# A change to a kernel

A Trainium2 kernel in raw Bass. Each change is traced through the code before it is run; then its result is given, and at the end why.

## The inputs

From the reference program:

~~~python
kernel_name = 'mk_flamingo_gated_d1_seqx_r4_e6a9f2'
~~~

The reference program's inputs, by name, type and shape:

~~~text
x: float32 [4, 512, 256]
ctx_1024: float32 [4, 1024, 256]
g_xattn: float32 [1]
g_ffn: float32 [1]
L0_xattn_cos: float32 [1024, 32]
L0_xattn_sin: float32 [1024, 32]
L0_xattn_ln_lat_g: float32 [256]
L0_xattn_ln_lat_b: float32 [256]
L0_xattn_ln_ctx_g: float32 [256]
L0_xattn_ln_ctx_b: float32 [256]
L0_xattn_Wq: float32 [256, 1024]
L0_xattn_Wkv: float32 [256, 2048]
L0_xattn_Wo: float32 [1024, 256]
L0_xattn_bo: float32 [256]
L0_ffn_w1: float32 [4, 256, 1024]
L0_ffn_b1: float32 [4, 1024]
L0_ffn_w2: float32 [4, 1024, 256]
L0_ffn_b2: float32 [4, 256]
L0_ffn_wr: float32 [256, 4]
L0_ffn_br: float32 [4]
~~~

## The kernel

This version passes the check below. Parts that the changes do not touch are left out, as marked.

~~~python
from contextlib import ExitStack
import concourse.bass as bass
from concourse import mybir
ALU = mybir.AluOpType
ACT = mybir.ActivationFunctionType
F32 = mybir.dt.float32
F32R = mybir.dt.float32r
EPS = 1e-5
CLIP = 11.0
EXP_LOW, EXP_HIGH = 1.6701700790245659e-05, 59874.14171519782
def flamingo_kernel(nc, x, ctx_in, g_xattn, g_ffn, cos, sin, lat_g, lat_b, ctx_g, ctx_b, w_q, w_kv, w_o, b_o,
                    w_1, b_1, w_2, b_2, w_r, b_r, out):
    P = 128
    B, N, D = x.shape
    S = ctx_in.shape[1]
    INNER = w_q.shape[1]
    HALF = cos.shape[1]
    DH = 2 * HALF
    E, _, HID = w_1.shape
    KT = D // P
    UNITS = INNER // (4 * DH)
    UW = 4 * DH
    ST = S // P
    NT = N // P
# ... lines 25 to 28 left out
    MT = HID // P
    EARLY = (B - 1) * NT
    TS = 256
    TOKENS = B * N
    JOBS = (2 * TOKENS) // TS + E - 1
    FULL = (2 * EARLY * P) // TS - E + 1
    OPEN = FULL + E
# ... lines 36 to 41 stand in the diff
            return stack.enter_context(nc.sbuf_tensor(name, [P] + shape, dt))
        def ps(name, width):
            return stack.enter_context(nc.psum_tensor(name, [P, width], F32))
        def sem(name):
            return stack.enter_context(nc.semaphore(name))
        w2all = sb("w2all", [E * 2 * MT * D], F32R)
# ... lines 48 to 51 left out
        lat_t = acts[:, 4 * S:4 * S + 4 * N].rearrange("p (l k n) -> p l k n", l=2, k=KT)
        o_sp = acts[:, 4 * S + 4 * N:].rearrange("p (l q n) -> p l q n", l=2, q=2)
        x_k = acts[:, 4 * S:4 * S + 4 * N].rearrange("p (t l k n) -> p t l k n", t=2, l=2, k=KT)
        q_hid = sb("q_hid", [8 * N], F32R)
        q_sp = q_hid[:, 0:4 * N].rearrange("p (r l n) -> p r l n", r=2, l=2)
        hid_sp = q_hid[:, 0:4 * N].rearrange("p (r l n) -> p r l n", r=4, l=2)
# ... lines 58 to 62 left out
        pall = prob[:].rearrange("p a h n -> p (a h n)")
        wkv_raw = pall.rearrange("p (u k w n) -> p u k w n", u=4, k=KT, w=2)
        acc = sb("acc", [2, 2 * N])
        xacc = sb("xacc", [B * NT, D])
# ... lines 67 to 70 left out
        rows = sb("rows", [4, REC])
        more = sb("more", [4, REC])
# ... lines 73 to 94 left out
        sel = sb("sel", [4, 2, 2])
        target = sb("target", [4, 2], mybir.dt.int32)
        r_keep = sb("r_keep", [48])
# ... lines 98 to 131 left out
        f_neg = f_stats[:, 40:40 + 2 * NT]
        f_mv = f_stats[:, 96:128].rearrange("p (t c) -> p t c", c=2)
        f_rs = f_stats[:, 128:160].rearrange("p (a t) -> p a t", a=2)
# ... lines 135 to 140 stand in the diff
        temp = lat_r[:].rearrange("p t d -> p (t d)")
        blank = temp[:, 760:760 + REC]
        r_counts = temp[:, 0:96]
# ... lines 144 to 165 left out
        y_all = [lat_r[:], acc[:, 0, :].rearrange("p (t d) -> p t d", t=NT), more[:, :, 0:D]]
# ... lines 167 to 170 left out
        mi = ps("mi", N)
        hb = [kv[:], sc[0][:, 0:N], sc[0][:, N:2 * N], pv[:]]
        yb = [sc[1][:, 0:N], sc[1][:, N:2 * N]]
        xs_d = nc.dram_tensor("slots_x", [JOBS * TS, REC], F32)
        ys_d = nc.dram_tensor("tokens_y", [2 * TOKENS, D], F32)
# ... lines 176 to 186 left out
        const2 = sem("const2")
# ... lines 188 to 239 left out
        slots_clear = sem("slots_clear")
# ... lines 241 to 249 left out
        s_tr = sem("s_tr")
        s_high = sem("s_high")
        s_ready = sem("s_ready")
# ... lines 253 to 259 stand in the diff
        cs_out = sem("cs_out")
        y_took = sem("y_took")
        z_took = sem("z_took")
        ld_b2 = sem("ld_b2")
        ld_c = [sem("ld_c0"), sem("ld_c1")]
# ... lines 265 to 270 stand in the diff
        f_ldw = [sem("f_ldw0"), sem("f_ldw1")]
        f_stat = sem("f_stat")
        f_agg = sem("f_agg")
# ... lines 274 to 287 left out
        w_low = sem("w_low")
# ... lines 289 to 293 left out
        h_mm = sem("h_mm")
# ... lines 295 to 298 left out
        y_mm = sem("y_mm")
        fin = sem("fin")
# ... lines 301 to 309 left out
        QH = N // 2
# ... lines 311 to 314 left out
        def wait(eng, semaphore, count):
            if count > 0:
                eng.wait_ge(semaphore, count)
# ... lines 318 to 333 left out
        def piece_raw(piece):
            i = RAW_OF[piece]
            spare = more[:].rearrange("p t d -> p (t d)")[:, 0:1024]
# ... lines 337 to 339 left out
        def piece_of(piece, part):
            if piece < KT:
                return w1_of(0, piece, part)
            at = (piece - KT) * 2048 + part * 1024
# ... lines 344 to 349 stand in the diff
            if part == 0:
                return q_hid[:, 4 * N + k * 1024:4 * N + (k + 1) * 1024]
            return (wq[:].rearrange("p l k n -> p (l k n)"), acts[:, 4 * S + 4 * N:4 * S + 4 * N + 1024])[k]
        def w2_of(e, m, part):
            return w2all[:, bass.ds(e * 4096 + (m // 4 * 2 + part) * 1024 + m % 4 * D, D)]
# ... lines 355 to 366 left out
        def raw_of(job, k):
            if job == 1:
                return wraw[:, k * 1024:(k + 1) * 1024]
            at = (job % 2 * KT + k) * 1024
# ... lines 371 to 393 left out
        def _(sp):
            def bcast(v):
                return v.rearrange("(a n) -> a n", a=1).to_broadcast([P, v.shape[0]])
            def load_ctx(b, t):
                wait(sp, c_tr, tile_no(b, t) - 3)
# ... lines 399 to 405 left out
            def load_wo(b, u, last):
# ... lines 407 to 410 left out
                for g in range(4):
                    half, h = g // 2, g % 2
                    at = h * DH + half * 32
                    sp.dma_start(w_raw[g * 32:(g + 1) * 32], w_o[u * UW:(u + 1) * UW, :].rearrange("(q p) n -> p q n", p=P)
                                 [at:at + 32]).then_inc(ld_wo, 16)
# ... lines 416 to 419 left out
            def before():
# ... lines 421 to 427 left out
                sp.dma_start(xacc[:, 0:NT, :], x[0].rearrange("(a p) d -> p a d", p=P)).then_inc(ld_x[0], 16)
# ... lines 429 to 441 left out
                for t in range(1, B):
                    sp.dma_start(xacc[:, t * NT:(t + 1) * NT, :], x[t].rearrange("(a p) d -> p a d", p=P)).then_inc(ld_x[1], 16)
            def step(b, u, s, last):
# ... lines 445 to 452 left out
                    load_ctx(b + 1, i - LOAD)
                if last and i == STEPS:
# ... lines 455 to 460 stand in the diff
                if last and u == UNITS - 1:
                    for piece in LOADS_AT[s]:
                        load_piece(piece, expert[0])
# ... lines 464 to 467 left out
            expert = [None]
            def load_piece(piece, e):
# ... lines 470 to 483 left out
                else:
                    src = w_2[(piece - KT) // 2].rearrange("(h m p) n -> h p m n", h=2, p=P)[(piece - KT) % 2]
                    sp.dma_start(piece_raw(piece).rearrange("p (m n) -> p m n", n=D), src).then_inc(ld_p[i], 16)
            def load_slots(k):
# ... lines 488 to 492 left out
                wait(sp, s_tr, k - 1)
                wait(sp, chosen, k - 1)
                sp.dma_start(x_slots[:, k % 2], xs_d[k * TS:(k + 1) * TS, :].rearrange("(i p) d -> p i d", p=P)
                             ).then_inc(ld_slot[k % 2], 16)
            def load_weights(job):
# ... lines 498 to 504 left out
                else:
                    sp.wait_ge(w_low, job - 2)
                at = job % 2 * KT * 1024
# ... lines 508 to 510 left out
            def load_constant(n):
                if n == 0:
                    sp.wait_ge(p_low, PIECES)
                wait(sp, c_took, 2 * (n - 1))
# ... lines 515 to 517 left out
            def load_tokens(n):
                b, r = n // 2, n % 2
                if n == 0:
                    sp.wait_ge(cs_mm, 1)
                    sp.wait_ge(y_done[0], 32 * ((DONE + 1) // 2))
                    sp.wait_ge(y_done[1], 32 * (DONE // 2))
# ... lines 524 to 535 stand in the diff
            sp.dma_start(b2_rows, b_2[:]).then_inc(ld_b2, 16)
            load_constant(0)
            load_constant(1)
# ... lines 539 to 543 left out
                if 6 <= k < 13:
                    load_constant(2 * (k - 5))
                    load_constant(2 * (k - 5) + 1)
# ... lines 547 to 558 stand in the diff
        def _(pool):
            g = nc.gpsimd
            def ctx_scale(b, t):
# ... lines 562 to 565 left out
            def lat_scale(b):
# ... lines 567 to 570 left out
                def chain(ins):
                    n[0] = n[0] + 1
                    ins.then_inc(l_ch, 1)
                    pool.wait_ge(l_ch, n[0])
# ... lines 575 to 580 left out
                g.tensor_tensor(e1, e2, r, ALU.mult).then_inc(l_scale, 1)
            def wq_low(b, u):
                pool.wait_ge(wq_high, b * UNITS + u + 1)
                g.tensor_tensor(wq[:, 1], w_raw[:], wq[:, 0].bitcast(F32), ALU.subtract).then_inc(wq_ready, 1)
            def wo_low(b, u):
                pool.wait_ge(wo_high, b * UNITS + u + 1)
                g.tensor_tensor(wo[:, 1], w_raw[:], wo[:, 0].bitcast(F32), ALU.subtract).then_inc(wo_ready, 1)
            def rotate(b, u, t):
# ... lines 589 to 591 left out
                wait(pool, rot, n)
                g.tensor_tensor(rot_s[:].rearrange("p (h a c) -> p h a c", h=4, a=2), kh[:, :, ::-1, :],
                                sinb[:, t].unsqueeze(1).to_broadcast([P, 4, 2, HALF]), ALU.mult).then_inc(rot2, 1)
# ... lines 595 to 602 left out
            def rows_scale(lo, hi):
                pool.wait_ge(f_kept, hi // NT)
                n = hi - lo
                g.tensor_tensor(f_rs[:, 0, lo:hi], f_mv[:, lo:hi, 1], eps[:, 0:1].to_broadcast([P, n]), ALU.add).then_inc(f_eps, 1)
                pool.wait_ge(f_eps, 1 if lo == 0 else 2)
                g.tensor_tensor(f_rs[:, 1, lo:hi], f_rs[:, 0, lo:hi], mhalf[:, 0:1].to_broadcast([P, n]),
                                ALU.pow).then_inc(f_rstd, 1)
                if lo == 0:
                    pool.wait_ge(f_rstd, 1)
                    g.tensor_tensor(f_neg, f_mv[:, 0:hi, 0], f_rs[:, 1, 0:hi], ALU.mult).then_inc(neg_mean, 1)
                    pool.wait_ge(neg_mean, 1)
                    g.tensor_scalar(f_neg, f_neg, -1.0, None, ALU.mult).then_inc(neg_mean, 1)
            def scatter(n):
# ... lines 616 to 622 stand in the diff
                    pool.wait_ge(rows_out, NT)
                if n == 16:
                    pool.wait_ge(rec_out, 3)
# ... lines 626 to 629 left out
            def scatter_late(n):
                j, r = EARLY + n // 2, n % 2
                if n == 0:
                    pool.wait_ge(r_routed, 2)
                    pool.wait_ge(rec_out, 4)
                g.indirect_dma_start(xs_d[:], bass.IndirectOffsetOnAxis(ap=route[:, r, j:j + 1], axis=0),
                                     scatter_row(j), None,
# ... lines 637 to 642 stand in the diff
                                         bounds_check=2 * TOKENS - 1, oob_is_err=False).then_inc(y_done[k % 2], 16)
            def w1_low(job, chunk):
                k, cols = chunk // 2, slice(chunk % 2 * 512, (chunk % 2 + 1) * 512)
# ... lines 646 to 650 left out
                low = g.tensor_tensor(w1_of(job, k, 1)[:, cols], raw_of(job, k)[:, cols],
                                      w1_of(job, k, 0)[:, cols].bitcast(F32), ALU.subtract)
                if chunk == 3:
                    low.then_inc(w_low, 1)
            def before():
# ... lines 656 to 659 left out
                g.memset(more[:], 0.0).then_inc(f_norm, NT)
# ... lines 661 to 663 left out
                g.affine_select(out=ident[:], in_=ident[:], compare_op=ALU.not_equal, fill=1.0, base=0,
                                pattern=[[-1, P]], channel_multiplier=1).then_inc(const, 1)
                g.affine_select(out=tri[:], in_=ones[:], compare_op=ALU.is_gt, fill=0.0, base=0,
                                pattern=[[1, P]], channel_multiplier=-1).then_inc(const2, 1)
                g.iota(index[:], pattern=[[1, 24]], base=0, channel_multiplier=0,
                       allow_small_or_imprecise_dtypes=True).then_inc(const2, 1)
                g.iota(spans[:], pattern=[[TS, 6]], base=TS, channel_multiplier=0,
                       allow_small_or_imprecise_dtypes=True).then_inc(const2, 1)
                g.iota(token[:], pattern=[[P, B * NT]], base=-FAR, channel_multiplier=1,
                       allow_small_or_imprecise_dtypes=True).then_inc(const2, 1)
                g.iota(below[:], pattern=[[1, E + 1], [-1, E]], base=0, channel_multiplier=0,
                       allow_small_or_imprecise_dtypes=True).then_inc(const2, 1)
                pool.wait_ge(const2, 5)
                g.tensor_scalar(below[:], below[:], 0.0, None, ALU.is_gt).then_inc(const2, 1)
# ... lines 678 to 688 left out
            def step(b, u, s, last):
# ... lines 690 to 708 left out
                if last and i == STEPS:
                    pool.wait_ge(l_tr, 2 * B)
                    g.memset(blank, 0.0).then_inc(zeroed, 1)
# ... lines 712 to 714 left out
            for job in range(1, JOBS):
                for chunk in range(4):
                    w1_low(job, chunk)
                for n in range(*LATE_SCATTERS.get(job, (0, 0))):
                    scatter_late(n)
                if job == 2:
# ... lines 721 to 728 stand in the diff
            def bcast(v):
                return v.rearrange("(a n) -> a n", a=1).to_broadcast([P, v.shape[0]])
            def k_split(b, u, t):
                act.wait_ge(k_tr, kv_no(b, u, t) + 1)
                a.activation(k_part(u, t, 0), tr[:, 0:UW].rearrange("p (j s) -> p j s", j=2), ACT.Copy).then_inc(k_out, 1)
            def kv_evac(b, u, t):
                act.wait_ge(kv_ready, kv_no(b, u, t) + 1)
                wait(act, rot2, kv_no(b, u, t))
                bank = kv_bank(b, u, t)
                a.activation(k_raw[:], bank[:, 0:UW], ACT.Copy).then_inc(kraw_out, 1)
                a.activation(val[:, u % 2, t, :], bank[:, UW:2 * UW], ACT.Copy).then_inc(kv_out, 1)
            def ctx_affine(b, t, bank, high=True):
                act.wait_ge(c_tr, tile_no(b, t) + 1)
                wait(act, c_ready, tile_no(b, t))
                for dst in ((ctx_t[:, 0, :, t * P:(t + 1) * P], c_aff) if high else (c_aff,)):
                    for k in range(KT):
                        last = a.activation(dst[:, k, :], bank[:, k * P:(k + 1) * P], ACT.Identity,
                                            scale=affine[:, 2, k:k + 1], bias=affine[:, 3, k:k + 1])
                last.then_inc(c_affd, 1)
            def lat_affine(b, hf, bank):
                act.wait_ge(l_tr, b * 2 + hf + 1)
                wait(act, l_ready, b * 2 + hf)
                if hf == 0 and b:
                    act.wait_ge(f_lmm, 2 * b + 1)
                for dst in (lat_t[:, 0, :, hf * QH:(hf + 1) * QH], l_aff):
                    for k in range(KT):
                        last = a.activation(dst[:, k, :], bank[:, k * QH:(k + 1) * QH], ACT.Identity,
                                            scale=affine[:, 0, k:k + 1], bias=affine[:, 1, k:k + 1])
                last.then_inc(l_affd, 1)
            def o_round(b, p):
                act.wait_ge(o_norm, pair_no(b, p) + 1)
                a.activation(o_sp[:, 0, p % 2, :], recip[:], ACT.Copy).then_inc(o_high, 1)
# ... lines 761 to 766 left out
            def wq_round(b, u):
                act.wait_ge(ld_wq, (b * UNITS + u + 1) * 16)
                a.activation(wq[:, 0], w_raw[:], ACT.Copy).then_inc(wq_high, 1)
            def wo_round(b, u):
                act.wait_ge(ld_wo, (b * UNITS + u + 1) * 64)
                a.activation(wo[:, 0], w_raw[:], ACT.Copy).then_inc(wo_high, 1)
            def q_round(b, p):
                act.wait_ge(q_mm, pair_no(b, p) + 1)
                a.activation(q_sp[:, p % 2, 0, :], mi[:], ACT.Copy).then_inc(q_high, 1)
# ... lines 776 to 830 left out
            def step(b, u, s, last):
# ... lines 832 to 859 left out
                if last and i == R_RANK + 1:
                    act.wait_ge(f_diff, 1)
                    a.activation(f_tmp[:, 0:EARLY, :], f_logit[:, 0:EARLY, :], ACT.Exp).then_inc(f_exp, 1)
# ... lines 863 to 873 left out
            def gelu(n):
                job, m = n // MT, n % MT
                act.wait_ge(h_mm, n + 1)
                h = hidden_bank(n)[:, 0:TS]
                a.activation(h, h, ACT.Gelu, bias=b1k[:, n:n + 1]).then_inc(h_act, 1)
                if m in ACT_HIGHS:
                    act.wait_ge(h_act, n + 1)
                    wait(act, y_mm, n - 3)
                    a.activation(hid_sp[:, n % 4, 0, 0:TS], h, ACT.Identity, bias=ngbk[:, n:n + 1]).then_inc(h_higha, 1)
            def bias_gelu(lo, hi, part):
# ... lines 884 to 886 left out
                a.activation(ngbk[:, lo:hi], gbk[:, lo:hi], ACT.Copy, scale=-1.0).then_inc(ngbk_done, 1)
# ... lines 888 to 890 left out
            for n in range(JOBS * MT):
# ... lines 892 to 903 left out
                if job == LATE_RANK - 1 and m == 6:
                    x_out(B, 0, tr[:], 0)
                    x_out(B, 1, mi[:], 1)
                if job == LATE_RANK and m == 6:
                    act.wait_ge(f_diff, 2)
# ... lines 909 to 922 stand in the diff
            v = nc.vector
            def ctx_stats(b, t):
                dve.wait_ge(ld_ctx[t % 4], b * (16 * ST // 4) + 16 * (t // 4 + 1))
                v.bn_stats(c_bn[:, t % 4, :], rows[:, t % 4, 0:D]).then_inc(c_st, 1)
            def ctx_aggregate(b, t):
                v.bn_aggr(c_mv[:, t % 4, :], c_bn[:, t % 4, :]).then_inc(c_ag, 1)
            def ctx_norm(b, t):
                dve.wait_ge(c_rstd, tile_no(b, t) + 1)
                v.tensor_scalar(rows[:, t % 4, 0:D], rows[:, t % 4, 0:D], c_mv[:, t % 4, 0:1], c_rs[:, t % 4, 1:2],
                                ALU.subtract, ALU.mult).then_inc(c_norm, 1)
            def ctx_low(b, t):
                dve.wait_ge(c_affd, tile_no(b, t) + 1)
                v.tensor_tensor(ctx_t[:, 1, :, t * P:(t + 1) * P], c_aff[:], ctx_t[:, 0, :, t * P:(t + 1) * P].bitcast(F32),
                                ALU.subtract).then_inc(c_ready, 1)
            def ctx_split(t):
# ... lines 938 to 940 left out
                v.tensor_tensor(ctx_t[:, 1, :, t * P:(t + 1) * P], c_aff[:], ctx_t[:, 0, :, t * P:(t + 1) * P].bitcast(F32),
                                ALU.subtract).then_inc(c_ready, 1)
            def k_low(b, u, t):
                dve.wait_ge(k_out, kv_no(b, u, t) + 1)
                v.tensor_tensor(k_part(u, t, 1), tr[:, 0:UW].rearrange("p (j s) -> p j s", j=2),
                                k_part(u, t, 0).bitcast(F32), ALU.subtract).then_inc(k_ready, 1)
            def lat_stats(b, t):
                first = b == 0
                dve.wait_ge(ld_x[0 if first else 1], 16 if first else 16 * (B - 1))
                row = xacc[:, b * NT + t, :]
                v.bn_stats(l_bn[:, t, :], row).then_inc(l_st, 1)
            def lat_aggregate(b, t):
                v.bn_aggr(l_mv[:, t, :], l_bn[:, t, :]).then_inc(l_ag, 1)
            def lat_norm(b, t):
                dve.wait_ge(l_scale, b + 1)
                row = xacc[:, b * NT + t, :]
                v.tensor_scalar(lat_r[:, t, :], row, l_mv[:, t, 0:1], l_rs[:, 0, t:t + 1],
                                ALU.subtract, ALU.mult).then_inc(l_norm, 1)
            def lat_low(b, hf):
                dve.wait_ge(l_affd, b * 2 + hf + 1)
                sl = slice(hf * QH, (hf + 1) * QH)
                v.tensor_tensor(lat_t[:, 1, :, sl], l_aff[:], lat_t[:, 0, :, sl].bitcast(F32),
                                ALU.subtract).then_inc(l_ready, 1)
# ... lines 964 to 1015 left out
            def residual(b, u, hf, bank=mi):
                dve.wait_ge(wo_mm, (b * UNITS + u) * 2 + hf + 1)
                dst = xacc[:, b * NT + 2 * hf:b * NT + 2 * hf + 2, :]
# ... lines 1019 to 1157 left out
            def rows_bias(j, first):
                if first == 0:
                    dve.wait_ge(ld_bo, 16)
                row = row_at(xacc, j)
# ... lines 1162 to 1166 left out
            def rows_keep(b):
                dve.wait_ge(f_agg, b * NT + NT)
                dst = f_mv[:, b * NT:(b + 1) * NT, :]
# ... lines 1170 to 1182 left out
            def logits(b, hf):
                dve.wait_ge(f_lmm, 2 * b + hf + 2)
                at = b * NT + 2 * hf
# ... lines 1186 to 1192 left out
            def chain(ins):
                n_chain[0] += 1
                ins.then_inc(f_chain, 1)
                dve.wait_ge(f_chain, n_chain[0])
# ... lines 1197 to 1232 left out
            def take_counts():
                dve.wait_ge(r_count, 1)
                v.tensor_copy(r_counts, tr[:, UW:UW + 2 * EARLY * E]).then_inc(r_read, 1)
# ... lines 1236 to 1251 left out
            def route_slots():
# ... lines 1253 to 1260 left out
                v.tensor_copy(route[:, :, 0:EARLY], r_slot[:, :, 0:EARLY]).then_inc(r_routed, 1)
# ... lines 1262 to 1272 left out
            def tile_biases(lo, hi):
                K = hi - lo
                held = r_owner[:, lo:hi]
                v.tensor_tensor(mine[:, lo:hi, :], held.unsqueeze(2).to_broadcast([P, K, E]),
                                index[:, 0:E].unsqueeze(1).to_broadcast([P, K, E]), ALU.is_equal).then_inc(mine_out, 1)
                b1e = b1t[:].rearrange("p (e m) -> p e m", e=E)
                for e in range(E):
                    ins = v.scalar_tensor_tensor(r_bias[:, e, 0:K], held.unsqueeze(2).to_broadcast([P, K, MT]), float(e),
                                                 b1e[:, e].unsqueeze(1).to_broadcast([P, K, MT]), ALU.is_equal, ALU.mult)
                chain(ins)
                v.tensor_reduce(b1k[:, lo * MT:hi * MT].rearrange("p (k m) -> p k m", m=MT),
# ... lines 1284 to 1290 stand in the diff
                chain(v.tensor_copy(r_counts[:, 0:2 * NT * E], mi[:, 2 * P:2 * P + 2 * NT * E]))
                totals = r_counts[:, NT * E:2 * NT * E].rearrange("p (t e) -> p e t", e=E)
                chain(v.tensor_reduce(r_num, totals, mybir.AxisListType.X, ALU.add))
                chain(v.tensor_tensor(r_num, r_num, r_rem, ALU.add))
                chain(v.tensor_tensor(r_over[:, :, 0:2], r_num.unsqueeze(2).to_broadcast([P, E, 2]),
                                      spans[:, 0:2].unsqueeze(1).to_broadcast([P, E, 2]), ALU.is_gt))
                chain(v.tensor_reduce(r_tiles, r_over[:, :, 0:2], mybir.AxisListType.X, ALU.add))
                chain(v.tensor_tensor(r_prod[:, 0:E], below[:, 0:E], r_tiles.unsqueeze(1).to_broadcast([P, E, E]), ALU.mult))
# ... lines 1299 to 1304 left out
            def late_places():
                place = r_counts[:, 0:NT * E].rearrange("p (t e) -> p t e", e=E)
                at, fit = r_pos[:, 0:NT], r_fit[:, 0:NT]
# ... lines 1308 to 1314 left out
            def late_slots():
                places(r_pos[:, 0:NT], f_rank[:, EARLY:, :], NT)
                v.tensor_copy(route[:, :, EARLY:], r_slot[:, :, 0:NT]).then_inc(r_routed, 1)
# ... lines 1318 to 1324 left out
            def piece_low(piece):
                dve.wait_ge(p_high, piece + 1)
                v.tensor_tensor(piece_of(piece, 1), piece_raw(piece), piece_of(piece, 0).bitcast(F32),
                                ALU.subtract).then_inc(p_low, 1)
            def slots_low(k):
                dve.wait_ge(s_high, k + 1)
                v.tensor_tensor(x_k[:, k % 2, 1], slot_bank(k)[:].rearrange("p (k n) -> p k n", k=KT), x_k[:, k % 2, 0].bitcast(F32),
                                ALU.subtract).then_inc(s_ready, 1)
# ... lines 1333 to 1345 left out
            def constant(n):
# ... lines 1347 to 1351 left out
                for i in range(2):
                    src, c = w2_st[:, n % 2, i], gb[:, e * MT + 2 * q + i:e * MT + 2 * q + i + 1]
                    if n == i == 0:
                        v.tensor_scalar(c_part, src, c, None, ALU.mult).then_inc(c_took, 1)
                    else:
                        dve.wait_ge(c_took, 2 * n + i)
                        v.scalar_tensor_tensor(c_part, src, c, c_part, ALU.mult, ALU.add).then_inc(c_took, 1)
            def constant_sum():
                dve.wait_ge(cs_mm, 1)
                v.tensor_scalar(csum, mi[:, 0:D], fgate, None, ALU.mult).then_inc(cs_out, 1)
                dve.wait_ge(cs_out, 1)
            def finish(t):
                dst = xacc[:, t * NT:(t + 1) * NT, :]
                v.tensor_tensor(dst, dst, csum.unsqueeze(1).to_broadcast([P, NT, D]), ALU.add).then_inc(fin, 1)
            def hidden(n):
                dve.wait_ge(h_act, n + 1)
                wait(dve, y_mm, n - 3)
                m = n % MT
                src, dst, c = hidden_bank(n)[:, 0:TS], hid_sp[:, n % 4], gbk[:, n:n + 1]
                if m in ACT_HIGHS:
                    dve.wait_ge(h_higha, n // MT * len(ACT_HIGHS) + ACT_HIGHS.index(m) + 1)
                else:
                    v.tensor_scalar(dst[:, 0, 0:TS], src, c, None, ALU.subtract).then_inc(h_high, 1)
                    own = [q for q in range(MT) if q not in ACT_HIGHS]
                    dve.wait_ge(h_high, n // MT * len(own) + own.index(m) + 1)
                v.scalar_tensor_tensor(dst[:, 1, 0:TS], src, c, dst[:, 0, 0:TS].bitcast(F32),
                                       ALU.subtract, ALU.subtract).then_inc(h_ready, 1)
            def copy_slots(k):
                dve.wait_ge(y_mm, (k + 1) * MT)
                wait(dve, y_done[k % 2], 32 * (k // 2))
                for i in range(2):
                    last = v.tensor_scalar(y_st[:, k % 2, i], yb[k % 2][:, i * D:(i + 1) * D], sel[:, k % 4, i, 0:1], None,
                                           ALU.mult)
                last.then_inc(y_copied, 1)
            def add_tokens(n):
                b = n // 2
                dve.wait_ge(ld_y[n % 3], 16 * (n // 3 + 1))
                dve.wait_ge(fin, B)
# ... lines 1390 to 1401 stand in the diff
                job, m = n // MT, n % MT
                if n == OPEN * MT:
                    dve.wait_ge(gbk_done, 2)
# ... lines 1405 to 1408 left out
                    normalise(B - 1, PAIRS - 1)
                if n == 2:
                    o_low(B - 1, PAIRS - 1)
# ... lines 1412 to 1423 stand in the diff
                        rows_stats(EARLY + t, t)
                if job == 1 and m == 0:
# ... lines 1426 to 1429 left out
                if job == 1 and m in (6, 7):
                    late_norm(EARLY + 2 * (m - 6))
# ... lines 1432 to 1438 left out
                if job == LATE_RANK + 1:
# ... lines 1440 to 1443 left out
                    if m == 6:
                        last_gates(EARLY, B * NT)
                    if m == 7:
                        late_slots()
                        records(EARLY)
# ... lines 1449 to 1454 left out
                    constant(2 * (job - 6) + m - 5)
                if job == 14 and m == 7:
# ... lines 1457 to 1469 stand in the diff
            def three(dst, lhs, rhs, start, stop, **kw):
                mm(dst, lhs(0), rhs(0), start=start, stop=False, **kw)
                mm(dst, lhs(0), rhs(1), start=False, stop=False, **kw)
                return mm(dst, lhs(1), rhs(0), start=False, stop=stop, **kw)
            def ctx_turn(b, t, bank):
                pe.wait_ge(c_norm, tile_no(b, t) + 1)
                for k in range(KT):
                    last = nc.tensor.transpose(bank[:, k * P:(k + 1) * P], rows[:, t % 4, k * P:(k + 1) * P], ident[:])
# ... lines 1478 to 1492 left out
            def kv_make(b, u, t):
                pe.wait_ge(c_ready, tile_no(b, t) + 1)
                wait(pe, rot1, t - 1 if is_first(b, u) else kv_no(b, u, t))
# ... lines 1496 to 1500 left out
            def k_turn(b, u, t):
                pe.wait_ge(rot, kv_no(b, u, t) + 1)
                wait(pe, k_ready, kv_no(b, u, t))
# ... lines 1504 to 1506 left out
            def score(b, u, s, i):
# ... lines 1508 to 1512 left out
                wait(pe, exp_done[i], step_no(b, u, s))
# ... lines 1514 to 1519 left out
            def values(b, u, s):
# ... lines 1521 to 1525 left out
                for i in range(2):
                    pe.wait_ge(clamped[i], step_no(b, u, s) + 1)
                    for g in range(4):
                        half, h = g // 2, g % 2
                        at = (2 * j + h) * DH + half * 32
# ... lines 1531 to 1533 left out
            def denominators(b, p):
                for i in range(2):
                    pe.wait_ge(summed[i], (pair_no(b, p) + 1) * 3)
                    for g in range(4):
                        half, h = g // 2, g % 2
                        at = h * N + half * QH
# ... lines 1540 to 1542 left out
            def direct(b, u, s):
# ... lines 1544 to 1548 left out
                for i in range(2):
                    for g in range(4):
                        half, h = g // 2, g % 2
                        at = h * N + half * QH
# ... lines 1553 to 1577 left out
            def count_slots():
                pe.wait_ge(r_masked, 1)
                pe.wait_ge(const2, 3)
                at = UW + EARLY * E
# ... lines 1582 to 1587 left out
            def late_counts():
                pe.wait_ge(r_masked, 2)
                at, end = 2 * P, 2 * P + NT * E
# ... lines 1591 to 1680 left out
            def hidden(n):
                job, m = n // MT, n % MT
                if m == 0:
                    pe.wait_ge(s_ready, job + 1)
                    if job:
                        pe.wait_ge(w_low, job)
# ... lines 1687 to 1694 left out
                for k in range(KT):
                    last = three(hidden_bank(n)[:, 0:TS], lambda l: w1_of(job, k, l)[:, m * P:(m + 1) * P],
                                 lambda l: x_k[:, job % 2, l, k, :], k == 0, k == KT - 1)
                last.then_inc(h_mm, 1)
            expert = [None]
            def outputs(n):
                job, m = n // MT, n % MT
# ... lines 1702 to 1704 left out
                if m == 0:
                    wait(pe, y_copied, job - 1)
                    if job in (0, OPEN):
# ... lines 1708 to 1715 stand in the diff
                pe.wait_ge(c_took, 2 * E * NT)
                pe.wait_ge(ld_b2, 16)
                mm(mi[:, 0:D], ones[:], c_part, start=True, stop=False)
                mm(mi[:, 0:D], ones[0:E, :], b2_rows, start=False, stop=True).then_inc(cs_mm, 1)
# ... lines 1720 to 1725 left out
            for n in range(JOBS * MT):
                job, m = n // MT, n % MT
# ... lines 1728 to 1740 left out
                if job == LATE_RANK - 1 and m == 5:
# ... lines 1742 to 1745 left out
                    x_turn(1, mi)
                if job == LATE_RANK - 1 and m == 7:
                    pe.wait_ge(f_raw, 2 * B + 2)
                    router(B, 0, mi, 0, 0)
                    router(B, 1, mi, 1, 2)
                if job == LATE_RANK and m == 4:
                    pe.wait_ge(f_lout, 2 * B + 2)
# ... lines 1753 to 1758 stand in the diff
def kernel(**inputs):
    import numpy as np
    import concourse.bacc as bacc
# ... lines 1762 to 1772 left out
~~~

## The check

Each version is built for the chip and then run in the instruction-level simulator with its race detector on. The run must end, and the outputs must be finite and agree with the reference within bounds. A version can fail by a data race, a semaphore race, a deadlock, NaN or inf, wrong values, a read of memory that it has not written, or a refusal by the build. The simulator fills memory that was never written with NaN and refuses most reads of bytes that still belong to an earlier tile.

## Change 1, to the kernel above

~~~diff
--- before.py
+++ after.py
@@ -36,6 +36,7 @@
     DONE = (2 * EARLY * P) // TS + E
     REC = D + 2 * E
     FAR = 4 * TOKENS
+    LAST = JOBS - 1
     assert (P, KT, ST, NT, STEPS, DH, N) == (128, 2, 8, 4, ST, 64, 512)
     with ExitStack() as stack:
         def sb(name, shape, dt=F32):
@@ -135,6 +136,11 @@
         c_part = recip[:, 0:D]
         csum = recip[:, D:2 * D]
         b2_rows = k_raw[0:E]
+        z_rows = pall[:, 0:2 * 4 * D].rearrange("p (r i d) -> p r i d", r=2, d=D)
+        slot_no = pall[:, 4 * N:5 * N]
+        hot = q_hid[:, 4 * N:6 * N].rearrange("p (i n) -> p i n", i=2)
+        y_sp = q_hid[:, 6 * N:8 * N].rearrange("p (i l d) -> p i l d", i=2, l=2)
+        local = r_keep[:, 28:32].rearrange("p (a i) -> p a i", a=2)
         w2_st = acc[:, 0, :].rearrange("p (b m n) -> p b m n", b=2, m=2)
         xt_raw = [l_aff[:], w_raw[:]]
         y_st = acc[:, 1, :].rearrange("p (b i n) -> p b i n", b=2, i=2)
@@ -253,7 +259,7 @@
         y_copied = sem("y_copied")
         y_done = [sem("y_done0"), sem("y_done1")]
         ld_y = [sem(f"ld_y{i}") for i in range(3)]
-        ld_z = [sem(f"ld_z{i}") for i in range(NT)]
+        ld_z = sem("ld_z")
         gbk_done = sem("gbk_done")
         ngbk_done = sem("ngbk_done")
         cs_mm = sem("cs_mm")
@@ -265,6 +271,9 @@
         c_took = sem("c_took")
         chosen = sem("chosen")
         late_scattered = sem("late_scattered")
+        hot_ready = sem("hot_ready")
+        y_high = sem("y_high")
+        y_late = sem("y_late")
         rec_out = sem("rec_out")
         g_eps = sem("g_eps")
         g_rstd = sem("g_rstd")
@@ -344,6 +353,10 @@
             return w2all[:, at:at + 1024]
         def hidden_bank(n):
             return sc[1][:, N:2 * N] if n in (3, 7) else hb[n % 4]
+        def out_of(job, i):
+            if job == LAST and i:
+                return mi[:, 0:D]
+            return yb[job % 2][:, i * D:(i + 1) * D]
         def w1_of(job, k, part):
             if job % 2 == 0:
                 return acts[:, (part * KT + k) * 1024:(part * KT + k + 1) * 1024]
@@ -455,6 +468,10 @@
                     sp.wait_ge(zeroed, 1)
                     sp.dma_start(xs_d[:].rearrange("(t p) d -> p t d", p=P),
                                  blank.unsqueeze(1).to_broadcast([P, JOBS * TS // P, REC])).then_inc(slots_clear, 16)
+                    for r in range(2):
+                        at = r * TOKENS + (B - 1) * N
+                        sp.dma_start(ys_d[at:at + N, :].rearrange("(t p) d -> p t d", p=P),
+                                     blank[:, 0:D].unsqueeze(1).to_broadcast([P, NT, D])).then_inc(slots_clear, 16)
                 if last and i == 3 * STEPS - 3:
                     sp.wait_ge(r_owned, 1)
                     expert[0] = sp.value_load(owner[0:1, 0:1], min_val=0, max_val=E - 1)
@@ -524,12 +541,13 @@
                 wait(sp, y_took, n - 2)
                 at = r * TOKENS + b * N
                 sp.dma_start(y_all[n % 3], ys_d[at:at + N, :].rearrange("(i p) d -> p i d", p=P)).then_inc(ld_y[n % 3], 16)
-            def load_last(i):
-                if i == 0:
-                    sp.wait_ge(y_done[0], 32 * ((JOBS + 1) // 2))
-                    sp.wait_ge(y_done[1], 32 * (JOBS // 2))
-                at = (B - 1) * N + i * P
-                sp.dma_start(rows[:, i, 0:D], ys_d[at:at + P, :]).then_inc(ld_z[i], 16)
+            def load_last():
+                sp.wait_ge(y_done[0], 32 * (JOBS // 2))
+                sp.wait_ge(y_done[1], 32 * (JOBS // 2))
+                sp.wait_ge(w_low, JOBS - 1)
+                for r in range(2):
+                    at = r * TOKENS + (B - 1) * N
+                    sp.dma_start(z_rows[:, r], ys_d[at:at + N, :].rearrange("(i p) d -> p i d", p=P)).then_inc(ld_z, 16)
             attention(before, step)
             load_weights(2)
             sp.wait_ge(rot, B * BS)
@@ -547,12 +565,14 @@
             for n in range(2 * (B - 1)):
                 load_tokens(n)
             for b in range(B - 1):
-                sp.wait_ge(y_took, 2 * b + 2)
+                if b == B - 2:
+                    load_last()
+                    sp.wait_ge(y_late, 2)
+                else:
+                    sp.wait_ge(y_took, 2 * b + 2)
                 sp.dma_start(out[b].rearrange("(a p) d -> p a d", p=P), xacc[:, b * NT:(b + 1) * NT, :]).then_inc(stored, 16)
-            for i in range(NT):
-                load_last(i)
             for i in range(0, NT, 2):
-                sp.wait_ge(z_took, 2 * i + 2)
+                sp.wait_ge(z_took, 2 + i // 2 + 1)
                 sp.dma_start(out[B - 1][i * P:(i + 1) * P, :], xacc[:, EARLY + i, :]).then_inc(stored, 16)
             sp.wait_ge(stored, 16 * (B - 1 + NT))
         @block.gpsimd
@@ -616,7 +636,7 @@
                 j, r = (n // 2 + (2 * NT, 0, NT)[n // 8]) % EARLY, n % 2
                 if n == 0:
                     pool.wait_ge(r_routed, 1)
-                    pool.wait_ge(slots_clear, 16)
+                    pool.wait_ge(slots_clear, 48)
                     pool.wait_ge(rec_out, 1)
                 if n == 8:
                     pool.wait_ge(rec_out, 2)
@@ -637,6 +657,8 @@
                                      bounds_check=JOBS * TS - 1, oob_is_err=False).then_inc(late_scattered, 16)
             def scatter_y(k):
                 pool.wait_ge(y_copied, k + 1)
+                if k == 0:
+                    pool.wait_ge(slots_clear, 48)
                 for i in range(2):
                     g.indirect_dma_start(ys_d[:], bass.IndirectOffsetOnAxis(ap=target[:, k % 4, i:i + 1], axis=0),
                                          y_st[:, k % 2, i, :], None,
@@ -721,8 +743,16 @@
                     rows_scale(EARLY, B * NT)
                 if job > 1:
                     scatter_y(job - 2)
+            g.iota(slot_no, pattern=[[1, N]], base=0, channel_multiplier=0,
+                   allow_small_or_imprecise_dtypes=True).then_inc(const2, 1)
             scatter_y(JOBS - 2)
-            scatter_y(JOBS - 1)
+            for r in range(2):
+                n = 2 * (B - 2) + r
+                pool.wait_ge(ld_y[n % 3], 16 * (n // 3 + 1))
+                pool.wait_ge(fin, B)
+                wait(pool, y_late, r)
+                dst = xacc[:, (B - 2) * NT:(B - 1) * NT, :]
+                g.tensor_tensor(dst, dst, y_all[n % 3], ALU.add).then_inc(y_late, 1)
         @block.scalar
         def _(act):
             a = nc.scalar
@@ -909,14 +939,12 @@
                     a.activation(f_tmp[:, EARLY:, :], f_logit[:, EARLY:, :], ACT.Exp).then_inc(f_exp, 1)
                 if job == LATE_RANK + 5 and m == 6:
                     bias_gelu(OPEN * MT, JOBS * MT, 1)
-            act.wait_ge(y_done[0], 32 * ((JOBS + 1) // 2))
-            act.wait_ge(y_done[1], 32 * (JOBS // 2))
-            act.wait_ge(y_took, 2 * (B - 1))
-            for i in range(NT):
-                at = TOKENS + (B - 1) * N + i * P
-                act.dma_start(more[:, i, 0:D], ys_d[at:at + P, :]).then_inc(ld_z[i], 16)
+            act.wait_ge(y_mm, JOBS * MT)
+            for i in range(2):
+                a.activation(y_sp[:, i, 0], out_of(LAST, i), ACT.Copy,
+                             scale=sel[:, LAST % 4, i, 0:1]).then_inc(y_high, 1)
             for i in range(1, NT, 2):
-                act.wait_ge(z_took, 2 * i + 2)
+                act.wait_ge(z_took, 2 + i // 2 + 1)
                 act.dma_start(out[B - 1][i * P:(i + 1) * P, :], xacc[:, EARLY + i, :]).then_inc(stored, 16)
         @block.vector
         def _(dve):
@@ -1284,7 +1312,7 @@
                                 r_bias[:, :, 0:K].rearrange("p e k m -> p k m e"),
                                 mybir.AxisListType.X, ALU.add).then_inc(r_biased, 1)
             def route_biases():
-                dve.wait_ge(slots_clear, 16)
+                dve.wait_ge(slots_clear, 48)
                 tile_biases(0, OPEN)
             def late_spill():
                 dve.wait_ge(r_count, 2)
@@ -1390,12 +1418,29 @@
                 wait(dve, y_took, n)
                 dst = xacc[:, b * NT:(b + 1) * NT, :]
                 v.tensor_tensor(dst, dst, y_all[n % 3], ALU.add).then_inc(y_took, 1)
-            def add_last(i):
-                dve.wait_ge(ld_z[i], 16 * 2)
-                row = xacc[:, EARLY + i, :]
-                for r in range(2):
-                    wait(dve, z_took, 2 * i + r)
-                    v.tensor_tensor(row, row, (rows, more)[r][:, i, 0:D], ALU.add).then_inc(z_took, 1)
+            def last_places():
+                chain(v.tensor_scalar(local[:, 0], sel[:, LAST % 4, :, 1], float(FAR - (B - 1) * N), None, ALU.add))
+                chain(v.tensor_scalar(local[:, 1], local[:, 0], float(TOKENS), -float(TOKENS), ALU.is_ge, ALU.mult))
+                chain(v.tensor_tensor(local[:, 0], local[:, 0], local[:, 1], ALU.add))
+            def one_hot(i):
+                if i == 0:
+                    dve.wait_ge(const2, 7)
+                    dve.wait_ge(h_mm, LAST * MT)
+                v.tensor_scalar(hot[:, i], slot_no, local[:, 0, i:i + 1], None, ALU.is_equal).then_inc(hot_ready, 1)
+            def split_last(i):
+                dve.wait_ge(y_high, i + 1)
+                v.scalar_tensor_tensor(y_sp[:, i, 1], out_of(LAST, i), sel[:, LAST % 4, i, 0:1],
+                                       y_sp[:, i, 0].bitcast(F32), ALU.mult, ALU.subtract).then_inc(y_copied, 1)
+            def add_rows(r):
+                dve.wait_ge(ld_z, 32)
+                wait(dve, z_took, r)
+                dst = xacc[:, EARLY:, :]
+                v.tensor_tensor(dst, dst, z_rows[:, r], ALU.add).then_inc(z_took, 1)
+            def add_last(half):
+                dve.wait_ge(cs_mm, half + 2)
+                dve.wait_ge(z_took, 2)
+                dst = xacc[:, EARLY + 2 * half:EARLY + 2 * half + 2, :].rearrange("p t d -> p (t d)")
+                v.tensor_tensor(dst, dst, hb[half][:], ALU.add).then_inc(z_took, 1)
             piece_low(PIECES - 1)
             dve.wait_ge(gbk_done, 1)
             for n in range(JOBS * MT):
@@ -1412,12 +1457,14 @@
                 if n == 4:
                     residual(B - 1, UNITS - 1, 0)
                     residual(B - 1, UNITS - 1, 1, pv)
-                if m == 2 and job:
+                if job and m == (1 if job == LAST else 2):
                     copy_slots(job - 1)
                 if m == 3 and job + 1 < JOBS:
                     slots_low(job + 1)
                 if m == 4 and job + 1 < JOBS:
                     choose(job + 1)
+                    if job + 1 == LAST:
+                        last_places()
                 if job == 0 and m in (6, 7):
                     dve.wait_ge(wo_out, B * UNITS * 2)
                     for t in range(2 * m - 12, 2 * m - 10):
@@ -1457,13 +1504,19 @@
                     constant_sum()
                 if job in (15, 16) and m in (5, 7):
                     finish(2 * (job - 15) + m // 7)
-                if job == 17 and m in (5, 7):
-                    add_tokens(m // 7)
-                if job == 18 and m % 2:
-                    add_tokens(2 + m // 2)
-            copy_slots(JOBS - 1)
-            for i in range(NT):
-                add_last(i)
+                if job == LAST - 1 and m > 4:
+                    add_tokens(m - 5)
+                if job == LAST and m == 2:
+                    add_tokens(3)
+                if job == LAST and m in (4, 5):
+                    one_hot(m - 4)
+            dve.wait_ge(y_mm, JOBS * MT)
+            for i in range(2):
+                split_last(i)
+            for r in range(2):
+                add_rows(r)
+            for half in range(2):
+                add_last(half)
         @block.tensor
         def _(pe):
             mm = nc.tensor.matmul
@@ -1708,8 +1761,8 @@
                         pe.wait_ge(r_owned, 1 + job // OPEN)
                     expert[0] = pe.value_load(expert_of(job), min_val=0, max_val=E - 1)
                 for i in range(2):
-                    last = three(yb[job % 2][:, i * D:(i + 1) * D], lambda l: hid_sp[:, n % 4, l, i * P:(i + 1) * P],
-                                 lambda l: w2_of(expert[0], m, l), m == 0 and i == 0, m == MT - 1 and i == 1,
+                    last = three(out_of(job, i), lambda l: hid_sp[:, n % 4, l, i * P:(i + 1) * P],
+                                 lambda l: w2_of(expert[0], m, l), m == 0 and (i == 0 or job == LAST), m == MT - 1 and (i == 1 or job == LAST),
                                  skip_group_check=True)
                 last.then_inc(y_mm, 1)
             def constants():
@@ -1753,6 +1806,19 @@
                     late_counts()
                 if job == 14 and m == 4:
                     constants()
+            pe.wait_ge(hot_ready, 2)
+            for half in range(2):
+                for i in range(2):
+                    for l in range(2):
+                        if half == l == 0:
+                            pe.wait_ge(y_high, i + 1)
+                        if half == 0 and l == 1:
+                            pe.wait_ge(y_copied, JOBS - 1 + i + 1)
+                        for t in range(2):
+                            at = (2 * half + t) * P
+                            last = mm(hb[half][:, t * D:(t + 1) * D], hot[:, i, at:at + P], y_sp[:, i, l, :],
+                                      start=i == l == t == 0, stop=i == l == t == 1, skip_group_check=True)
+                last.then_inc(cs_mm, 1)
 INPUTS = ["x", "ctx_1024", "g_xattn", "g_ffn", "L0_xattn_cos", "L0_xattn_sin", "L0_xattn_ln_lat_g", "L0_xattn_ln_lat_b",
           "L0_xattn_ln_ctx_g", "L0_xattn_ln_ctx_b", "L0_xattn_Wq", "L0_xattn_Wkv", "L0_xattn_Wo", "L0_xattn_bo",
           "L0_ffn_w1", "L0_ffn_b1", "L0_ffn_w2", "L0_ffn_b2", "L0_ffn_wr", "L0_ffn_br"]
~~~

### Trace

1. Hunks in order.
- `LAST = JOBS - 1`.
- New views: `z_rows`, `slot_no` in `pall`; `hot`, `y_sp` in `q_hid[4N:8N]`; `local` in `r_keep[28:32]`.
- `ld_z` becomes one semaphore; `hot_ready`, `y_high`, `y_late` are new.
- `out_of`: half i=1 of the last job goes to `mi[:, 0:D]`.
- SP blanks the last batch's rows of `ys_d`; `slots_clear` waits become 48.
- `load_last` fills `z_rows`; the store waits change.
- Pool: iota into `slot_no`, `scatter_y(JOBS-1)` removed, two adds into `xacc` batch B-2.
- ACT: copies into `y_sp[:, i, 0]`.
- DVE: `last_places`, `one_hot`, `split_last`, `add_rows`, `add_last`, moved `add_tokens`.
- PE: start flags for LAST, one-hot matmuls into `hb[0]`, `hb[1]`.

2. Numbers. KT=2 gives D=256; N=512. `finish` covers t=0..3, so B=4 and TOKENS=2048. The old code adds tokens in job 18, the last, so JOBS=19=16+E-1, E=4, LAST=18. EARLY=12, DONE=12+4=16, MT=8, FAR=8192.

3. `slots_clear`. Three DMAs add 16 each, and every printed wait is 48, the full count, so no partial sum meets it. The blanking of `ys_d` precedes the first scatter through `pool.wait_ge(slots_clear, 48)` at k=0. `blank` lies in `lat_r`, and DVE waits 48 in `route_biases`; some of the other writers of `lat_r` are left out.

4. `load_last` counts. `scatter_y` now runs k=0..17: nine even, nine odd, 32 each, so 288 on each semaphore. `32 * (JOBS // 2)` = 288, which matches. `ld_z` is waited at 32, both DMAs.

5. Aliases in `pall`. `z_rows` is `pall[0:2048]`, `slot_no` is `pall[2048:2560]`. Judging by `at = (job % 2 * KT + k) * 1024`, raw weights for even jobs sit at 0..2048 and odd at 2048..4096, if the left-out return indexes `pall`. The last even readers are ACT's high copy and `w1_low(18)`; `sp.wait_ge(w_low, JOBS - 1)` = 18 closes that. The iota overwrites odd space last read by `w1_low(17)` on Pool. Pool order alone is no barrier between cores. The waits inside `w1_low` are left out, so the ordering against job 17's readers is not provable here.

6. `hot` and `y_sp`. `w1_of(odd, k, 0)` is `q_hid[4N + k*1024 ...]`, which is 2048..4096: `hot` covers k=0, `y_sp` covers k=1. The last PE reader is hidden job 17, n up to 143. `one_hot(0)` waits `h_mm >= LAST*MT` = 144, and `one_hot(1)` follows it on DVE. ACT waits `y_mm >= 152` before writing `y_sp`. Pool's reads in `w1_low(17)` precede PE's `w_low >= 17`. All ordered.

7. `const2`. Six increments exist in `before`; the new iota makes 7 and `one_hot` waits 7. Could the cycle close through Pool? The iota comes after `scatter_y(16)`, which needs `y_copied >= 17`, given by `copy_slots(16)` at job 17, m=2. No cycle. `copy_slots(17)` at job 18, m=1 needs `y_mm >= 144` and `y_done[1] >= 256` (k=15), both available by then if PE issues `outputs(143)` without needing `hidden(146)` from DVE; that loop lag is left out, and `hidden(145)` on DVE precedes the copy.

8. `local`. `sel[:, 2, :, 1]` is read right after `choose(18)` on DVE; whether `choose` ends in a same-engine wait is left out. `token` starts at base -FAR, so `sel[...,1]` appears to hold a row index less FAR. Adding FAR-1536 gives row-1536. For a second-choice row, TOKENS+tok-1536 with tok in the last batch is 2048..2559, and subtracting 2048 gives 0..511. For a first-choice row in the last batch it is 0..511. An empty slot holds 0 from the blank record, giving 6656-2048=4608, no match.

9. Is job 18 free of early-batch tokens? `load_tokens` waits only on the first DONE=16 jobs for batches 0..2, so jobs 16..18 carry only last-batch tokens. A second-choice row of batch 2 landing at 512..., or batch 0..2 first-choice at negative values, would not match anyway except rows 2048+tok-1536 <512, which is impossible. The mapping holds.

10. PSUM for the last job. `yb[0]` is `sc[1][:, 0:N]`; i=1 goes to `mi`, a separate bank, so both halves take `start` at m=0 without clearing each other. `mi` was last read by `constant_sum` in job 14; PE's `y_copied >= 17` wait follows it. After `y_mm >= 152`, ACT reads `out_of(18,0)`, then `out_of(18,1)`. `split_last(0)` waits `y_high >= 1` and reads `yb[0]` while ACT reads `mi`: different banks. `split_last(1)` waits `y_high >= 2`. No collision.

11. One-hot matmuls. `hb[0]` is `kv`, `hb[1]` is `sc[0][:, 0:N]`; last hidden users n=148, 149 are read by ACT and DVE before `outputs` finish, and PE waits `y_high`, which follows `y_mm >= 152`. In each bank only the first matmul has `start`; t=1 finds bits clear and overwrites, the idiom given by the Trainium skill page "PSUM — Partial Sum Buffer". `y_copied` is 18 after `copy_slots(17)`, then 19, 20; PE waits 19 for i=0, 20 for i=1. `cs_mm` goes 1→2→3, matching `half + 2`. Both operands are F32R views of `q_hid`. `hb[half][:]` must be 512 wide; the width of `kv` is left out, but `bank[:, UW:2*UW]` with UW=256 needs 512.

12. `y_took` and `y_late`. DVE does tokens 0,1,2 in job 17 (m=5,6,7) and 3 in job 18. SP loads n=4 after `y_took >= 2`, n=5 after 3. Pool adds n=4 (`ld_y[1] >= 32`) and n=5 (`ld_y[2] >= 32`), after `fin >= 4`, chained by `y_late`. SP stores batch 2 after `y_late >= 2`. The removed ACT loads into `more` take their waits with them; nothing else needs them. `add_tokens(0)` in job 17 needs SP past `cs_mm` and `y_done` 256: scatters k≤15, issued by Pool in job 17's step after `w1_low(17)`. No cycle appears.

13. `z_took`. `add_rows` gives 1, 2; `add_last(0)` gives 3, `add_last(1)` 4, on disjoint tiles. Stores: i=0 waits 3, i=2 waits 4; ACT i=1 waits 3, i=3 waits 4. `finish(3)` precedes via `fin >= B` on DVE. Rows that job 18 owns stay zero in `ys_d` through the blanking, so nothing unwritten is read.

14. Weighing. Every printed count agrees, and every new PSUM access is separated by bank or wait. The riskiest new accesses are the write of `hot` over job 17's weights, closed by `dve.wait_ge(h_mm, LAST * MT)`, and the iota over raw weights plus the read of `sel` in `last_places`, which rest on left-out lines. A data race there is possible, not shown. The forecast is a pass.

Verdict before the run: it passes the check (chance of passing: 57 in 100).

### Result

The version passed the check. It also gave the right result on a Trainium2 chip.

## Why change 1 passed

A near version failed with a data race:

~~~text
PsumBankConflict: PSUM bank conflict (core 0): DVE READ(sc1) and the earlier Activation READ(sc1) both use PSUM bank 2, partitions 0-31, and nothing orders them: the earlier instruction is Activation instruction #1269 and engine DVE is only synchronized with Activation instructions through #1268.
Prior Instruction I-4896 : ACT Activation out=[dt.float32r@q_hid_set+3584:[[4096, 128], [1, 256]]] in=[dt.float32@sc1_set+256:[[1024, 128], [1, 256]], 0, dt.float32@sel_set+10:[[16, 128], [1, 1]], 0] func=ActivationFunctionType.Copy  update:S[y_high]++1
[cut]
~~~

From that version to this one:

~~~diff
--- before.py
+++ after.py
@@ -354,4 +354,8 @@
         def hidden_bank(n):
             return sc[1][:, N:2 * N] if n in (3, 7) else hb[n % 4]
+        def out_of(job, i):
+            if job == LAST and i:
+                return mi[:, 0:D]
+            return yb[job % 2][:, i * D:(i + 1) * D]
         def w1_of(job, k, part):
             if job % 2 == 0:
@@ -938,5 +942,5 @@
             act.wait_ge(y_mm, JOBS * MT)
             for i in range(2):
-                a.activation(y_sp[:, i, 0], yb[LAST % 2][:, i * D:(i + 1) * D], ACT.Copy,
+                a.activation(y_sp[:, i, 0], out_of(LAST, i), ACT.Copy,
                              scale=sel[:, LAST % 4, i, 0:1]).then_inc(y_high, 1)
             for i in range(1, NT, 2):
@@ -1426,5 +1430,5 @@
             def split_last(i):
                 dve.wait_ge(y_high, i + 1)
-                v.scalar_tensor_tensor(y_sp[:, i, 1], yb[LAST % 2][:, i * D:(i + 1) * D], sel[:, LAST % 4, i, 0:1],
+                v.scalar_tensor_tensor(y_sp[:, i, 1], out_of(LAST, i), sel[:, LAST % 4, i, 0:1],
                                        y_sp[:, i, 0].bitcast(F32), ALU.mult, ALU.subtract).then_inc(y_copied, 1)
             def add_rows(r):
@@ -1758,6 +1762,6 @@
                     expert[0] = pe.value_load(expert_of(job), min_val=0, max_val=E - 1)
                 for i in range(2):
-                    last = three(yb[job % 2][:, i * D:(i + 1) * D], lambda l: hid_sp[:, n % 4, l, i * P:(i + 1) * P],
-                                 lambda l: w2_of(expert[0], m, l), m == 0 and i == 0, m == MT - 1 and i == 1,
+                    last = three(out_of(job, i), lambda l: hid_sp[:, n % 4, l, i * P:(i + 1) * P],
+                                 lambda l: w2_of(expert[0], m, l), m == 0 and (i == 0 or job == LAST), m == MT - 1 and (i == 1 or job == LAST),
                                  skip_group_check=True)
                 last.then_inc(y_mm, 1)
~~~

The easiest place to break was the end of job LAST=18, where ACT and DVE both read the last job's outputs out of PSUM. `split_last(0)` waits only `y_high >= 1`, so DVE's read of half 0 may overlap ACT's copy of half 1.

In the near version both halves lay in `yb[0]` = `sc[1][:, 0:N]`: 512 fp32, one 2 KiB bank. The message names ACT's I-4896 reading `sc1_set+256`, which is half 1, as instruction #1269, while DVE is synchronized only through #1268; the DVE read is likely `split_last(0)`. The deciding rule comes from the Trainium skill page "PSUM — Partial Sum Buffer": two engines on one bank and quadrant collide, read against read and at disjoint columns included, and readers mostly get wrong data. The message agrees with it.

`if job == LAST and i: return mi[:, 0:D]` moves half 1 to another tensor, so the overlapping reads no longer share a bank, and `split_last(1)` waits `y_high >= 2`. The matching `m == 0 and (i == 0 or job == LAST)` gives `mi` its own start; without it the group would likely add onto the old sum of `constants` (not run). Earlier jobs keep both halves in one bank, and in the printed lines `copy_slots` reads them on DVE alone.

The trace in hindsight. Step 10 decided it: `split_last(0)` reads `yb[0]` while ACT reads `mi`.

Step 9 is imprecise in "A second-choice row of batch 2 landing at 512...": batch 2's second-choice rows land at 1536..2047, and it is batch 0's that begin at 512. Its conclusion stands, since none of them falls in 0..511. Step 10's claim that `constant_sum` was the last reader of `mi` is not provable from the printed lines, because `slots_low` reads a PSUM bank through `slot_bank(k)`, which is left out. No step's conclusion is shown false.

Steps 3, 5, 7, 8, 10 and 11 rested on left-out lines: some of the other writers of `lat_r`, `raw_of`, PE's loop lag, `choose`, `slot_bank`, the width of `kv`. Step 9 inferred job 18's tokens from DONE=16. The pass settles these for the tested inputs; step 14 ranked the PSUM reads too low.

To carry over. When a change splits a PSUM evacuation between ScalarE and VectorE with a per-piece semaphore, check which bank ScalarE's next piece reads while VectorE reads the current one, since disjoint columns of one bank still collide. A piece moved to its own bank needs its own start flag on the first matmul where an earlier matmul left the bits set on those columns over old data, as `constants` did in `mi`.
